# A change to a kernel

A Trainium2 kernel in raw Bass. Each change is traced through the code before it is run; then its result is given, and at the end why.

## The inputs

The reference program's inputs, by name, type and shape:

~~~text
L0_attn_x: float32 [8, 256, 128]
L0_attn_Wz: float32 [128, 128]
L0_attn_bz: float32 [128]
L0_attn_Wza: float32 [128, 128]
L0_attn_bza: float32 [128]
L0_attn_Wy: float32 [128, 128]
L0_attn_by: float32 [128]
L0_attn_Wya: float32 [128, 128]
L0_attn_bya: float32 [128]
L0_attn_norm_w: float32 [128]
L0_attn_lc_re: float32 [128]
L0_attn_lc_im: float32 [128]
L0_ffn_router_w: float32 [8, 128]
L0_ffn_rg: float32 [8, 128, 512]
L0_ffn_ru: float32 [8, 128, 512]
L0_ffn_rd: float32 [8, 512, 128]
L0_ffn_sg: float32 [128, 1024]
L0_ffn_su: float32 [128, 1024]
L0_ffn_sd: float32 [1024, 128]
L1_attn_W_attn: float32 [128, 384]
L1_attn_b_attn: float32 [384]
L1_attn_W_proj: float32 [128, 128]
L1_attn_b_proj: float32 [128]
L1_ffn_w1_w: float32 [512, 128]
L1_ffn_w1_s: float32 [512]
L1_ffn_w2_w: float32 [512, 128]
L1_ffn_w2_s: float32 [512]
L1_ffn_h1_w: float32 [512, 512]
L1_ffn_h1_s: float32 [512]
L1_ffn_h2_w: float32 [512, 512]
L1_ffn_h2_s: float32 [512]
L1_ffn_w3_w: float32 [128, 512]
L1_ffn_w3_s: float32 [128]
L2_attn_w_r: float32 [128, 128]
L2_attn_w_k: float32 [128, 128]
L2_attn_w_v: float32 [128, 128]
L2_attn_w_g: float32 [128, 128]
L2_attn_w_o: float32 [128, 128]
L2_attn_time_maa_k: float32 [128]
L2_attn_time_maa_v: float32 [128]
L2_attn_time_maa_r: float32 [128]
L2_attn_time_maa_g: float32 [128]
L2_attn_time_decay: float32 [16]
L2_attn_time_faaaa: float32 [16]
L2_attn_ln_g: float32 [128]
L2_attn_ln_b: float32 [128]
L2_ffn_wg_red: float32 [16, 128]
L2_ffn_wg: float32 [8, 16]
L2_ffn_w1: float32 [8, 128, 512]
L2_ffn_b1: float32 [8, 512]
L2_ffn_w2: float32 [8, 512, 128]
L2_ffn_b2: float32 [8, 128]
L3_attn_W: float32 [128, 384]
L3_ffn_w_gate: float32 [128, 8]
L3_ffn_w1: float32 [8, 128, 256]
L3_ffn_w3: float32 [8, 128, 256]
L3_ffn_w2: float32 [8, 256, 128]
~~~

## The kernel

This version passes the check below. Parts that the changes do not touch are left out, as marked.

~~~python
import math
from contextlib import ExitStack
import concourse.bass as bass
from concourse import mybir
F32 = mybir.dt.float32
BF16 = mybir.dt.bfloat16
I32 = mybir.dt.int32
U32 = mybir.dt.uint32
ALU = mybir.AluOpType
ACT = mybir.ActivationFunctionType
AX_X = mybir.AxisListType.X
P = 128
B, SEQ = 8, 256
N = B * SEQ
T = 512
NT = N // T
NTOK = N // P
# ... lines 18 to 20 left out
H, HD = 16, 8
# ... lines 22 to 46 left out
    at, out = 0, {}
# ... lines 48 to 53 left out
class Steps:
    def __init__(self, sem, names, turns=1, base=0):
        self.sem, self.names, self.base = sem, {n: k + 1 for k, n in enumerate(names)}, base
        self.per = len(names)
        self.end = base + turns * self.per
    def at(self, name, turn=0):
        return turn * self.per + (self.base + self.names[name])
    def turn_end(self, turn=0):
        return turn * self.per + (self.base + self.per)
def build(nc, d):
    ctx = ExitStack()
    with ctx:
# ... lines 66 to 75 left out
        wa = sb("wa", [P, 15360])
        wb = sb("wb", [P, 5632])
        work = sb("work", [P, 19968])
        rt = work[:, 10240:11520].rearrange("p (a b) -> p a b", b=NTOK * E)
        ps = ctx.enter_context(nc.psum_tensor("ps", [P, 8, T], F32))
# ... lines 81 to 85 left out
        def colv(name, rows=P):
            a, n = COL_AT[name]
            return cols[0:rows, a:a + n]
        def tab(name, rows=P):
            a, n = TAB_AT[name]
            return tabs[0:rows, a:a + n]
# ... lines 92 to 103 left out
        met = {n: sem(f"met_{n}") for n in ("pe", "act", "dve")}
        passed = {n: [0] for n in met}
        def meet(name, eng):
            passed[name][0] += 1
            eng.drain().then_inc(met[name], 1)
            for other in met:
                if other != name:
                    eng.wait_ge(met[other], passed[name][0])
        s = {}
        started = []
        def steps(key, names, turns=1, after=None):
            if after is None:
                s[key] = Steps(sem(key), names, turns, 1)
                started.append(s[key].sem)
            else:
                s[key] = Steps(s[after].sem, names, turns, s[after].end)
            return s[key]
        for L in range(4):
# ... lines 122 to 131 left out
        def ln_pe(L, eng):
            a, b = s[f"ln{L}_pe1"], s[f"ln{L}_pe2"]
            with eng.Fori(0, NT) as i:
                eng.matmul(bank(i), tab("ones_d"), tile(x, i), start=True, stop=True).then_inc(a.sem, 1)
            with eng.Fori(0, NT) as i:
                q = s[f"ln{L}_act1"]
                eng.wait_ge(q.sem, q.at("sq", i))
                eng.matmul(bank(i + 4), tab("ones_d"), tile(ln_sq, i), start=True, stop=True).then_inc(b.sem, 1)
            meet("pe", eng)
        def ln_dve(L, eng):
            a, b = s[f"ln{L}_dve1"], s[f"ln{L}_dve2"]
            with eng.Fori(0, NT) as i:
                q = s[f"ln{L}_pe1"]
                eng.wait_ge(q.sem, q.at("mean", i))
                eng.tensor_tensor(tile(xn, i), tile(x, i), bank(i), ALU.subtract).then_inc(a.sem, 1)
# ... lines 147 to 172 left out
        a0 = dict(sz=0, zc=2048, zs=4096, h=6144, rs=8192, hc=10240)
# ... lines 174 to 201 left out
                eng.matmul(bank(i), mat("y0"), tile(A0["h2"], i), start=True, stop=True)
# ... lines 203 to 235 left out
        def a0_dve(eng):
            c = s["a0_dve0"]
            eng.tensor_scalar(A0["hc"], tab("nxt_c"), col("lc_re"), None, ALU.mult).then_inc(c.sem, 1)
# ... lines 239 to 247 left out
                eng.scalar_tensor_tensor(out=tile(A0["h2"], i), in0=bank(i), scalar=col("bz"),
                                         in1=tile(A0["sz"], i), op0=ALU.add, op1=ALU.mult).then_inc(st.sem, 1)
# ... lines 250 to 274 left out
                eng.scalar_tensor_tensor(out=tile(A0["h2"], i), in0=tile(A0["h"], i), scalar=col("norm_w"),
                                         in1=tile(A0["rs"], i), op0=ALU.mult, op1=ALU.mult)\
# ... lines 277 to 290 left out
        rk = sb("rk", [P, 12, NTOK])
# ... lines 292 to 303 left out
        NTILES = {2: 24, 3: 39}
        assert NTILES[2] >= (N + E * (P - 1)) // P and NTILES[3] >= (2 * N + E * (P - 1)) // P
        SLOTS = {0: E * CAP, 2: (NTILES[2] + 3) * P, 3: (NTILES[3] + 3) * P}
        xg = {L: nc.dram_tensor(f"xg{L}", (SLOTS[L], P), F32, kind="Internal").ap() for L in SLOTS}
        yg = {L: nc.dram_tensor(f"yg{L}", (SLOTS[L] + P if L == 0 else NTILES[L] * P, P), F32, kind="Internal").ap()
# ... lines 309 to 313 left out
        GOT = {0: work[:, 14336:18432], 2: wa[:, 0:2048], 3: wa[:, 0:4096]}
# ... lines 315 to 338 left out
        for L in (0, 2, 3):
# ... lines 340 to 342 left out
        TW = P + E
# ... lines 344 to 346 left out
        def r_pe(L, eng):
# ... lines 348 to 356 left out
            for g in range(6):
                for n, t in enumerate(group(g)):
                    xt = xn[:, t * P:(t + 1) * P]
                    eng.matmul(ps[:, g, n * TW:n * TW + P], xt, ident, start=True, stop=True)
                    mm = eng.matmul(ps[:, g, n * TW + P:(n + 1) * TW], xt, rw, start=True, stop=True)
                mm.then_inc(st.sem, 1)
# ... lines 363 to 463 left out
                did(eng.tensor_tensor(c["st"], c["end"], c["nt"], ALU.subtract), "st")
                did(eng.tensor_scalar(c["base"], c["st"], float(P), -1.0, ALU.mult, ALU.add), "base")
# ... lines 466 to 505 left out
        def gather(L, eng):
            rows = yg[L].shape[0]
            if L == 0:
                eng.wait_ge(yg0_stored, 16 * NCH0)
            else:
                for k in range(3):
                    eng.wait_ge(s[f"x{L}_stored{k}"].sem, 16 * TURNS[L] + 1)
            for k in range(CH[L]):
                for t in range(NTOK):
                    eng.indirect_dma_start(GOT[L][:, k * N + t * P:k * N + (t + 1) * P], None, yg[L],
                                           bass.IndirectOffsetOnAxis(ap=slots[:, k, t:t + 1], axis=0),
                                           bounds_check=rows - 1, oob_is_err=False).then_inc(gathered[L], 16)
        for L in (0, 2, 3):
# ... lines 519 to 521 left out
        def b_act(L, eng):
            st = s[f"b{L}_act"]
            eng.wait_ge(gathered[L], 16 * NTOK * CH[L])
            for t in range(NTOK):
                g = GOT[L][:, t * P:(t + 1) * P]
                eng.activation(g, g, ACT.Copy, scale=Q["w1"][:, t:t + 1]).then_inc(st.sem, 1)
# ... lines 528 to 542 left out
        def b_pe(L, eng):
            st, ac, dv = s[f"b{L}_pe"], s[f"b{L}_act"], s[f"b{L}_dve"]
            for t in range(NTOK):
# ... lines 546 to 549 left out
                mm = eng.transpose(ps[:, t // 4, (t % 4) * P:(t % 4 + 1) * P], GOT[L][:, t * P:(t + 1) * P], ident)
                if t % 4 == 3:
                    mm.then_inc(st.sem, 1)
# ... lines 553 to 564 left out
        def sf0_pe(eng):
            st, dv = s["sf0_pe"], s["sf0_dve"]
            with eng.Fori(0, NT) as i:
                for k in range(NS + 2):
# ... lines 569 to 574 left out
                    if k >= 2:
                        j = k - 2
                        if j == 0:
                            eng.wait_ge(dv.sem, i * dv.per + dv.base)
# ... lines 579 to 637 left out
        def ef0_pe(eng):
            st, ac, dv = s["ef0_pe"], s["ef0_act"], s["ef0_dve"]
            def turn_tiles(c, src, name):
                for n in range(4):
                    a = c * T + n * P
                    mm = eng.transpose(ps[:, 6 + c % 2, n * P:(n + 1) * P], src[:, a:a + P], ident)
                mm.then_inc(st.sem, 1)
# ... lines 645 to 674 left out
        def ef0_act(eng):
            st, pe, dv = s["ef0_act"], s["ef0_pe"], s["ef0_dve"]
            for c in range(NCH0):
                eng.wait_ge(pe.sem, pe.at(f"in{c}"))
                eng.activation(xgT[:, c * T:(c + 1) * T], bank(6 + c % 2), ACT.Copy).then_inc(st.sem, 1)
            for k in range(NK0 + 3):
# ... lines 681 to 685 left out
                for c in outs0.get(k, []):
                    eng.wait_ge(pe.sem, pe.at(f"out{c}"))
                    eng.activation(xin0[:, c * T:(c + 1) * T], bank(6 + c % 2), ACT.Copy).then_inc(st.sem, 1)
# ... lines 689 to 704 left out
        TURNS = {2: NTILES[2] // 3, 3: NTILES[3] // 3}
# ... lines 706 to 713 left out
        x_in = [work[:, 18688 + k * P:18688 + (k + 1) * P] for k in range(3)]
        x_out = [work[:, 19072 + k * P:19072 + (k + 1) * P] for k in range(3)]
        x_b1 = [work[:, 11400 + k * 4:11404 + k * 4] for k in range(3)]
        T_BANK, Y_BANK = [0, 6, 7], [4, 5, 4]
        XO = ["g0", "g1", "y0", "g2", "y1", "y2"]
# ... lines 719 to 731 stand in the diff
            return [v % E, v // E % E, v // (E * E)]
        def weights_at(L, e):
            return e * EW[L] + EBASE[L]
        def x_sync(L, eng):
            pe, tn, dv = s[f"x{L}_pe"], s[f"x{L}_turned"], s[f"x{L}_dve"]
            ld = [s[f"x{L}_loaded{k}"].sem for k in range(3)]
            sd = [s[f"x{L}_stored{k}"].sem for k in range(3)]
            def load(t, k):
                eng.dma_start(x_in[k], xg[L][bass.ds(t * P, P), :]).then_inc(ld[k], 16)
            def store(t, k):
                eng.dma_start(yg[L][bass.ds(t * P, P), :], x_out[k]).then_inc(sd[k], 16)
# ... lines 743 to 746 left out
                eng.wait_ge(tn.sem, tn.at(f"t{k}"))
                load(3 + k, k)
            with eng.Fori(0, TURNS[L] - 1) as i:
                for k in range(3):
                    eng.wait_ge(dv.sem, dv.at(f"y{k}", i))
# ... lines 752 to 760 stand in the diff
            nb = NBX[L]
            def turn(k, j):
                eng.wait_ge(ld[k], j * 16 + 17)
                eng.transpose(ps[:, T_BANK[k], 0:P], x_in[k], ident).then_inc(tn.sem, 1)
            def first(k, i):
                eng.wait_ge(rd.sem, rd.at(f"r{k}", i))
                for n in range(4):
                    mm = eng.matmul(ps[:, 1 + k, n * P:(n + 1) * P], x_w[k][:, n * P:(n + 1) * P], x_T[k],
                                    start=True, stop=True)
                mm.then_inc(st.sem, 1)
            def second(k, i, at):
                q, nm = (ac, f"a{k}") if L == 2 else (dv, f"h{k}")
                eng.wait_ge(ld_w23, 16)
                eng.wait_ge(q.sem, q.at(nm, i))
                eng.wait_ge(dv.sem, dv.at("y0", i) if k == 2 else i * dv.per + dv.base)
                for n in range(nb):
                    mm = eng.matmul(ps[:, Y_BANK[k], 0:P], x_h[k][:, n * P:(n + 1) * P],
                                    wa[:, bass.ds(at + 512 + n * P, P)], start=(n == 0), stop=(n == nb - 1))
                mm.then_inc(st.sem, 1)
            for k in range(3):
                turn(k, 0)
            with eng.Fori(0, TURNS[L]) as i:
# ... lines 783 to 787 left out
                first(2, i)
                second(1, i, at[1])
                turn(1, i + 1)
                turn(2, i + 1)
# ... lines 792 to 798 stand in the diff
                    eng.wait_ge(pe.sem, pe.at(f"g{k}", i))
                    if L == 2:
                        for n in range(4):
                            a = eng.activation(x_h[k][:, n * P:(n + 1) * P], ps[:, 1 + k, n * P:(n + 1) * P],
                                               ACT.Gelu, bias=x_b1[k][:, n:n + 1])
# ... lines 804 to 809 stand in the diff
            sd = [s[f"x{L}_stored{k}"].sem for k in range(3)]
            def fetch(k, j, e, last=None):
                eng.wait_ge(tn.sem, tn.at(f"t{k}", j))
                eng.tensor_copy(x_w[k], wa[:, bass.ds(weights_at(L, e), 512)])
                if L == 2:
                    b = COL_AT["b1_2"][0]
                    if last is not None:
# ... lines 817 to 822 stand in the diff
                   .then_inc(st.sem, 1)
            def result(k, i, e):
                eng.wait_ge(sd[k], i * 16 + 1)
                eng.wait_ge(pe.sem, pe.at(f"y{k}", i))
                if L == 2:
                    eng.tensor_tensor(x_out[k], ps[:, Y_BANK[k], 0:P], wa[:, bass.ds(weights_at(L, e) + 2 * HID2, P)], ALU.add)\
# ... lines 829 to 832 left out
            for k, e in enumerate(experts_of(eng, 0)):
                fetch(k, 0, e)
            with eng.Fori(0, TURNS[L]) as i:
                here = experts_of(eng, i) if L == 2 else [None] * 3
                ahead = experts_of(eng, i + 1)
                if L == 3:
                    hidden(0, i)
# ... lines 840 to 849 stand in the diff
        VP = 16 * 136
        q1, k1, v1 = [work[:, k * N:(k + 1) * N] for k in range(3)]
        y1 = q1
        PR = 9 * HD
        qpk = [wa[0:PR, k * 4096:k * 4096 + 2048].bitcast(BF16).rearrange("p (h t) -> p h t", h=H) for k in range(2)]
        kpk = [wa[0:PR, k * 4096 + 2048:(k + 1) * 4096].bitcast(BF16).rearrange("p (h t) -> p h t", h=H)
# ... lines 856 to 860 left out
        p1 = [wa[:, 8192 + k * 1024:8192 + (k + 1) * 1024] for k in range(2)]
        pT = [wa[:, 10240 + k * 384:10240 + (k + 1) * 384] for k in range(3)]
        nmx = wa[:, 11392:11392 + 64]
        den1 = wa[:, 11456:11456 + 64]
        den_all = wa[:, 11520:11520 + 256]
        rden_all = wa[:, 11776:11776 + 256]
        rT = wa[0:16, 12032:12032 + 2048]
# ... lines 868 to 871 left out
        parts1["k"] = [wa[:, 12288 + k * 1024:12288 + (k + 1) * 1024].bitcast(BF16) for k in range(3)]
        pd1 = {nm: nc.dram_tensor(f"parts1_{nm}", (n, HD, H, N), BF16, kind="Internal").ap()
               for nm, n in (("q", 5), ("k", 3))}
        parts_out, v_zeroed = sem("parts_out"), sem("v_zeroed")
        packed1 = [f"c1_packed{a}" for a in range(2)]
        for nm in packed1:
            steps(nm, ["l"])
        assert o <= 19968
# ... lines 880 to 882 left out
        steps("p1_dve", ["q", "k", "qr", "kr", "qs", "ks"], NT, "p1_dve0")
        steps("p1_dve_v", ["v"], NT, "p1_dve")
        steps("p1_act", ["q1", "k1", "q2", "k2", "q3", "k3"], NT)
        def p1_pe(eng):
# ... lines 887 to 889 left out
            with eng.Fori(0, NT) as i:
                eng.matmul(bank(i), mat("q1"), tile(xn, i), start=True, stop=True).then_inc(st.sem, 1)
                eng.matmul(bank(i + 4), mat("k1"), tile(xn, i), start=True, stop=True).then_inc(st.sem, 1)
            for i in range(NT):
                eng.wait_ge(dv.sem, dv.at("q", i))
                for t in range(4 * i, 4 * i + 4):
                    mm = eng.matmul(ps[:, i, (t % 4) * P:(t % 4 + 1) * P], xn[:, t * P:(t + 1) * P], mat("v1"),
                                    start=True, stop=True)
                mm.then_inc(s["p1_pe_v"].sem, 1)
            meet("pe", eng)
        def p1_act(eng):
            st, dv = s["p1_act"], s["p1_dve"]
            with eng.Fori(0, NT) as i:
                for n, src in enumerate(("", "r", "s")):
                    for m, t in (("q", q1), ("k", k1)):
                        eng.wait_ge(dv.sem, dv.at(m + src, i))
                        eng.activation(tile(parts1[m][n], i), tile(t, i), ACT.Copy).then_inc(st.sem, 1)
            meet("act", eng)
        def p1_dve(eng):
            st, dz = s["p1_dve"], s["p1_dve0"]
            pe, ac = s["p1_pe"], s["p1_act"]
            for n, m in enumerate("qk"):
                w, b, bs_ = mat(m + "1"), col("b" + m), col(f"b{m}s")
                eng.tensor_tensor(rot[n], mat(m + "s1"), tab(f"sin{m}_row"), ALU.mult).then_inc(dz.sem, 1)
                eng.tensor_tensor(w, w, tab(f"cos{m}_row"), ALU.mult).then_inc(dz.sem, 1)
                eng.wait_ge(dz.sem, dz.at(m + "cos"))
                eng.tensor_tensor(w, w, rot[n], ALU.add).then_inc(dz.sem, 1)
                eng.tensor_scalar(bs_, bs_, tab("sin" + m), None, ALU.mult).then_inc(dz.sem, 1)
# ... lines 918 to 931 left out
            for i in range(NT):
                eng.wait_ge(pv.sem, pv.at("v", i))
                eng.tensor_copy(v1[:, i * T:(i + 1) * T], bank(i)).then_inc(sv.sem, 1)
            meet("dve", eng)
        def c1_sync(eng):
# ... lines 937 to 940 left out
            def pack(b, a):
                for r in range(3):
                    rows = slice(r * 3 * HD, (r + 1) * 3 * HD)
                    eng.dma_start(qpk[a][rows], pd1["q"][r:r + 3, :, :, bass.ds(b * SEQ, SEQ)]
                                  .rearrange("j d h t -> (j d) h t")).then_inc(s[packed1[a]].sem, 16)
                    eng.dma_start(kpk[a][rows], pd1["k"][0:3, :, :, bass.ds(b * SEQ, SEQ)]
                                  .rearrange("j d h t -> (j d) h t")).then_inc(s[packed1[a]].sem, 16)
# ... lines 948 to 989 left out
        def c1_pe(eng):
            st, dv, ac = s["c1_pe"], s["c1_dve"], s["c1_act"]
            with eng.Fori(0, B // 2) as i:
                for a in range(2):
                    pk = s[packed1[a]].sem
                    def S(n):
                        u, w = n // 3, n % 3
                        bk = ps[:, n % 4, :]
                        if n == 0:
                            eng.wait_ge(pk, i * 96 + 97)
                        if n >= 4:
                            m = n - 4
                            hl = 4 * (m // 3) + (3 if m % 3 == 0 else 2 * (m % 3) - 1)
                            eng.wait_ge(ac.sem, ac.at(f"{a}e{0 if m % 3 == 0 else 1}_{hl}", i))
                        if w == 0:
                            eng.matmul(bk.rearrange("p (h k) -> p h k", h=4), identb,
                                       causalb.rearrange("p (o k) -> p o k", o=1).broadcast_to([P, 4, P]),
                                       start=True, stop=False, skip_group_check=True)
                            for h in range(4 * u, 4 * u + 4):
                                mm = eng.matmul(bk[:, (h % 4) * P:(h % 4 + 1) * P], qpk[a][:, h, 0:P],
                                                kpk[a][:, h, 0:P], start=False, stop=(h % 4 == 3),
                                                skip_group_check=True)
                        else:
                            h0 = 4 * u + 2 * (w - 1)
                            o2 = bk.rearrange("p (h k) -> p h k", h=2)
                            eng.matmul(o2[:, :, P:SEQ], identb,
                                       causalb.rearrange("p (o k) -> p o k", o=1).broadcast_to([P, 2, P]),
                                       start=True, stop=False, skip_group_check=True)
                            for h in (h0, h0 + 1):
                                mm = eng.matmul(o2[:, h - h0, :], qpk[a][:, h, P:SEQ], kpk[a][:, h, :],
                                                start=False, stop=(h > h0), skip_group_check=True)
                        mm.then_inc(st.sem, 1)
# ... lines 1022 to 1032 left out
                    def pv(h):
                        eng.wait_ge(dv.sem, dv.at(f"{a}c{h}", i))
                        if h == 0 and a == 0:
                            eng.wait_ge(ac.sem, i * ac.per + ac.base)
# ... lines 1037 to 1039 left out
                        eng.matmul(yy[:, P:SEQ], vpad[a][1][:, h * P:(h + 1) * P], pT[h % 3][:, SEQ:SEQ + P],
                                   start=False, stop=(h == H - 1), skip_group_check=True).then_inc(st.sem, 1)
# ... lines 1042 to 1051 left out
        def c1_act(eng):
            st, pe, dv = s["c1_act"], s["c1_pe"], s["c1_dve"]
            eng.preload_act_table(ACT.Exp)
            with eng.Fori(0, B // 2) as i:
                for a in range(2):
# ... lines 1057 to 1075 left out
                    eng.wait_ge(pe.sem, pe.at(f"{a}Y{H - 1}", i))
# ... lines 1077 to 1079 left out
        def c1_dve(eng):
            st, pe, ac = s["c1_dve"], s["c1_pe"], s["c1_act"]
            eng.wait_ge(v_zeroed, 4)
            with eng.Fori(0, B // 2) as i:
                for a in range(2):
# ... lines 1085 to 1089 left out
                    def mx(n):
                        u, w = n // 3, n % 3
                        eng.wait_ge(pe.sem, pe.at(f"{a}S{n}", i))
# ... lines 1093 to 1096 left out
                        else:
                            h0 = 32 * a + 16 + 4 * u + 2 * (w - 1)
# ... lines 1099 to 1102 left out
                    for h in range(H):
                        eng.wait_ge(pe.sem, pe.at(f"{a}T{h}", i))
                        if h >= 3:
                            eng.wait_ge(pe.sem, pe.at(f"{a}Y{h - 3}", i))
# ... lines 1107 to 1109 left out
                    eng.wait_ge(ac.sem, ac.at(f"{a}e1_{H - 1}", i))
# ... lines 1111 to 1119 left out
        def o1_pe(eng):
            dz = s["o1_dve0"]
            eng.wait_ge(dz.sem, dz.at("rden"))
            for t in range(NTOK):
                mm = eng.transpose(ps[0:16, 4 + t // 4, (t % 4) * P:(t % 4 + 1) * P],
                                   rden_all[:, t * H:(t + 1) * H], ident)
            mm.then_inc(s["o1_pe0"].sem, 1)
# ... lines 1127 to 1136 left out
        def o1_dve(eng):
# ... lines 1138 to 1143 left out
            with eng.Fori(0, NT) as i:
                q = s["o1_pe"]
                eng.wait_ge(q.sem, q.at("bc", i))
                eng.tensor_tensor(tile(y1, i), tile(y1, i), bank(i), ALU.mult).then_inc(st.sem, 1)
                eng.wait_ge(st.sem, st.at("y", i))
                eng.tensor_scalar(tile(y1, i), tile(y1, i), col("bv"), None, ALU.add).then_inc(st.sem, 1)
# ... lines 1150 to 1158 left out
        at = 0
        for nm, n in (("w1", 512), ("w2", 512), ("h1", 2048), ("h2", 2048), ("w3", 512)):
# ... lines 1161 to 1172 left out
        def g1_pe(eng):
            st, dv = s["g1_pe_a"], s["g1_dve_a"]
            eng.wait_ge(ld_w1, 16)
            with eng.Fori(0, NT) as i:
                for j in range(4):
                    if j >= 2:
                        eng.wait_ge(dv.sem, dv.at(f"h{j - 2}", i))
                    else:
                        eng.wait_ge(dv.sem, i * dv.per + dv.base)
# ... lines 1182 to 1185 left out
            for nm, src, key, akey in (("h1", ha, "g1_pe_b", "g1_act_b"), ("h2", hb, "g1_pe_c", "g1_act_c")):
                st, ac = s[key], s[akey]
                with eng.Fori(0, NT) as i:
                    if nm == "h1":
                        eng.wait_ge(dv.sem, dv.turn_end(i))
                    else:
                        pa = s["g1_act_b"]
                        eng.wait_ge(pa.sem, pa.turn_end(i))
                    for o in range(4):
                        eng.wait_ge(ac.sem, i * ac.per + (ac.base - ac.per + o + 1))
                        for k in range(4):
                            mm = eng.matmul(bank(4 + o), tern[nm][:, k * 512 + o * P:k * 512 + (o + 1) * P],
                                            tile(src[k], i), start=(k == 0), stop=(k == 3))
                        mm.then_inc(st.sem, 1)
            st, ac, dv = s["g1_pe_d"], s["g1_act_c"], s["g1_dve_d"]
            with eng.Fori(0, NT) as i:
                eng.wait_ge(ac.sem, ac.turn_end(i))
                for k in range(4):
                    mm = eng.matmul(bank(i), tern["w3"][:, k * P:(k + 1) * P], tile(ha[k], i),
                                    start=(k == 0), stop=(k == 3))
                mm.then_inc(st.sem, 1)
            meet("pe", eng)
        def g1_act(eng):
            st, pe, dv = s["g1_act_a"], s["g1_pe_a"], s["g1_dve_a"]
            eng.preload_act_table(ACT.Silu)
            with eng.Fori(0, NT) as i:
                for j in range(4):
# ... lines 1213 to 1215 left out
                    else:
                        eng.wait_ge(dv.sem, i * dv.per + dv.base)
# ... lines 1218 to 1226 left out
        def g1_dve(eng):
# ... lines 1228 to 1234 left out
            st, pe = s["g1_dve_d"], s["g1_pe_d"]
            with eng.Fori(0, NT) as i:
                eng.wait_ge(pe.sem, pe.at("y", i))
                eng.scalar_tensor_tensor(out=tile(x, i), in0=bank(i), scalar=col("w3_s"), in1=tile(x, i),
                                         op0=ALU.mult, op1=ALU.add).then_inc(st.sem, 1)
# ... lines 1240 to 1249 stand in the diff
        wkt = wb[:, 2048:2064]
        wbt = wb[:, 2064:2192]
        lam = wb[:, 2192:2192 + 16]
        lamc = wb[:, 2208:2209]
        expo = wb[:, 2216:2232]
        g2 = wb[:, 2304:4352]
        steps("t2_act0", ["lam", "lamc", "wk", "wb"] + [f"d{h}" for h in range(H)])
        steps("t2_dve0", ["lamm", "lamcm", "ex"] + [f"m{h}" for h in range(H)] + [f"u{h}" for h in range(H)]
# ... lines 1258 to 1268 left out
        steps("p2_pe_k", ["k0", "k1", "s0"], 1, "p2_pe_v")
        def t2_act(eng):
# ... lines 1271 to 1275 left out
            eng.activation(wbt, tab("iota_q"), ACT.Exp, scale=lamc).then_inc(st.sem, 1)
            for h in range(H):
                eng.activation(decay[:, h * P:(h + 1) * P], tab("lag"), ACT.Exp, scale=lam[:, h:h + 1])\
                   .then_inc(st.sem, 1)
        def t2_dve(eng):
# ... lines 1281 to 1285 left out
            eng.tensor_scalar(expo, lam, tab("rev_j"), None, ALU.mult).then_inc(st.sem, 1)
            for h in range(H):
                dh = decay[:, h * P:(h + 1) * P]
                eng.wait_ge(ac.sem, ac.at(f"d{h}"))
                eng.tensor_tensor(dh, dh, tab("before"), ALU.mult).then_inc(st.sem, 1)
            for h in range(H):
                dh = decay[:, h * P:(h + 1) * P]
# ... lines 1293 to 1295 left out
            eng.wait_ge(st.sem, st.at(f"u{H - 1}"))
        def p2_pe(eng):
# ... lines 1298 to 1300 left out
            with eng.Fori(0, NT) as i:
                eng.wait_ge(d1.sem, i * d1.per + d1.base)
                eng.matmul(bank(0), mat("r2"), tile(mix["r"], i), start=True, stop=True).then_inc(st.sem, 1)
                eng.matmul(bank(1), mat("k2"), tile(mix["k"], i), start=True, stop=True).then_inc(st.sem, 1)
                eng.wait_ge(ac.sem, i * ac.per + ac.base)
                eng.matmul(bank(2), mat("g2"), tile(mix["g"], i), start=True, stop=True).then_inc(st.sem, 1)
            sv = s["p2_pe_v"]
            for t in range(NTOK):
                mm = eng.matmul(ps[:, 4 + t // 4, (t % 4) * P:(t % 4 + 1) * P], mix["v"][:, t * P:(t + 1) * P],
                                mat("v2"), start=True, stop=True)
                if t % 4 == 3:
                    mm.then_inc(sv.sem, 1)
            sk = s["p2_pe_k"]
            eng.wait_ge(d1.sem, d1.end)
            for b in range(B):
                mm = eng.matmul(ps[:, b // 4, (b % 4) * P:(b % 4 + 1) * P], mix["k"][:, b * SEQ:b * SEQ + P],
                                mat("k2"), start=True, stop=True)
                if b % 4 == 3:
                    mm.then_inc(sk.sem, 1)
# ... lines 1320 to 1322 left out
            for b in range(B):
                mm = eng.matmul(ps[:, 2 + b // 4, (b % 4) * P:(b % 4 + 1) * P], kw[:, b * P:(b + 1) * P],
                                v2[:, b * SEQ:b * SEQ + P], start=True, stop=True)
            mm.then_inc(sk.sem, 1)
# ... lines 1327 to 1336 left out
        def p2_dve(eng):
# ... lines 1338 to 1340 left out
            eng.tensor_tensor(d3[:, :, 1:SEQ], x3[:, :, 0:SEQ - 1], x3[:, :, 1:SEQ], ALU.subtract)\
# ... lines 1342 to 1348 left out
            with eng.Fori(0, NT) as i:
                eng.wait_ge(pe.sem, pe.at("r", i))
                eng.tensor_copy(tile(r2, i), bank(0)).then_inc(d1.sem, 1)
                eng.wait_ge(pe.sem, pe.at("k", i))
                eng.tensor_copy(tile(k2, i), bank(1)).then_inc(d1.sem, 1)
            pv, d2 = s["p2_pe_v"], s["p2_dve2"]
            for i in range(NT):
                eng.wait_ge(pv.sem, pv.at("v", i))
                eng.tensor_copy(v2[:, i * T:(i + 1) * T], bank(4 + i)).then_inc(d2.sem, 1)
            pk, d3s = s["p2_pe_k"], s["p2_dve3"]
            wk = wkt.rearrange("p (o h c) -> p o h c", o=1, c=1).broadcast_to([P, 4, H, HD])
            for n in range(2):
                eng.wait_ge(pk.sem, pk.at(f"k{n}"))
                eng.tensor_tensor(kw[:, n * T:(n + 1) * T].rearrange("p (b h c) -> p b h c", h=H, c=HD),
                                  bank(n).rearrange("p (b h c) -> p b h c", h=H, c=HD), wk, ALU.mult)\
                   .then_inc(d3s.sem, 1)
            eng.wait_ge(pk.sem, pk.at("s0"))
            same = tab("grp").rearrange("p (o c) -> p o c", o=1).broadcast_to([P, 4, P])
            for n in range(2):
                eng.scalar_tensor_tensor(out=s0[:, n * T:(n + 1) * T].rearrange("p (b c) -> p b c", c=P),
                                         in0=bank(2 + n).rearrange("p (b c) -> p b c", c=P), scalar=float(HD),
# ... lines 1370 to 1436 stand in the diff
        rwb = work[:, 12288:13312]
        steps("o2_dve0", ["rw", "x0", "x1"])
        steps("o2_dve1", ["c"], NT, "o2_dve0")
        steps("o2_dve2", ["n", "b", "g"], NT, "o2_dve1")
# ... lines 1441 to 1448 left out
        def o2_pe(eng):
            dz = s["o2_dve0"]
            eng.wait_ge(dz.sem, dz.at("rw"))
            for b in range(B):
                mm = eng.matmul(ps[:, b // 4, (b % 4) * P:(b % 4 + 1) * P], s0[:, b * P:(b + 1) * P],
                                rwb[:, b * P:(b + 1) * P], start=True, stop=True)
            mm.then_inc(s["o2_pe0"].sem, 1)
            eng.wait_ge(dz.sem, dz.at("x1"))
            with eng.Fori(0, NT) as i:
                eng.matmul(bank(i), tab("grp"), tile(y2q, i), start=True, stop=True).then_inc(s["o2_pe1"].sem, 1)
            with eng.Fori(0, NT) as i:
                q = s["o2_act1"]
                eng.wait_ge(q.sem, q.at("sq", i))
                eng.matmul(bank(i + 4), tab("grp"), tile(gn["q"], i), start=True, stop=True)\
# ... lines 1463 to 1486 left out
        def o2_dve(eng):
            st = s["o2_dve0"]
            r3 = r2.rearrange("p (b t) -> p b t", t=SEQ)
# ... lines 1490 to 1519 left out
        q3, k3, v3 = [work[:, k * N:(k + 1) * N] for k in range(3)]
# ... lines 1521 to 1525 left out
        def p3_pe(eng):
            st, dv = s["p3_pe"], s["p3_dve"]
            with eng.Fori(0, NT) as i:
                eng.wait_ge(dv.sem, i * dv.per + dv.base)
                eng.matmul(bank(0), mat("q3"), tile(xn, i), start=True, stop=True).then_inc(st.sem, 1)
                eng.matmul(bank(1), mat("k3"), tile(xn, i), start=True, stop=True).then_inc(st.sem, 1)
            for t in range(NTOK):
                mm = eng.matmul(ps[:, 4 + t // 4, (t % 4) * P:(t % 4 + 1) * P], xn[:, t * P:(t + 1) * P], mat("v3"),
                                start=True, stop=True)
                if t % 4 == 3:
                    mm.then_inc(s["p3_pe_v"].sem, 1)
            meet("pe", eng)
        def p3_dve(eng):
            st, pe = s["p3_dve"], s["p3_pe"]
            with eng.Fori(0, NT) as i:
                for nm, dst, k in (("q", q3, 0), ("k", k3, 1)):
                    eng.wait_ge(pe.sem, pe.at(nm, i))
# ... lines 1543 to 1555 left out
            steps(f"c3{half}_pe", [f"{a}{w}" for a in range(2) for w in ("S", "o")], B // 4, prev("pe"))
# ... lines 1557 to 1560 left out
        def c3_pe(half, eng):
            st, dv, ac = s[f"c3{half}_pe"], s[f"c3{half}_dve"], s[f"c3{half}_act"]
            with eng.Fori(0, B // 4) as i:
                for a in range(2):
                    b = i * 2 + a + half * (B // 2)
                    eng.wait_ge(ac.sem, ac.at(f"{a}k", i))
                    eng.wait_ge(dv.sem, i * dv.per + dv.base)
                    for c in range(2):
                        mm = eng.matmul(ps[:, a, c * SEQ:(c + 1) * SEQ], kst3[a][:, c * P:(c + 1) * P],
                                        q3[:, bass.ds(b * SEQ, SEQ)], start=True, stop=True)
                    mm.then_inc(st.sem, 1)
                    eng.wait_ge(dv.sem, dv.at(f"{a}v1", i))
                    for c in range(2):
                        mm = eng.matmul(ps[:, 2 + a, 0:SEQ], vs3[a][:, c * P:(c + 1) * P],
                                        pr3[a][:, c * SEQ:(c + 1) * SEQ], start=(c == 0), stop=(c == 1))
                    mm.then_inc(st.sem, 1)
            meet("pe", eng)
        def c3_act(half, eng):
            st, dv, pe = s[f"c3{half}_act"], s[f"c3{half}_dve"], s[f"c3{half}_pe"]
            eng.preload_act_table(ACT.Exp)
            with eng.Fori(0, B // 4) as i:
                for a in range(2):
                    eng.wait_ge(pe.sem, i * pe.per + pe.base)
                    eng.activation(kst3[a], k3[:, bass.ds((i * 2 + a + half * (B // 2)) * SEQ, SEQ)], ACT.Copy).then_inc(st.sem, 1)
# ... lines 1585 to 1590 left out
        def c3_dve(half, eng):
            st, pe, ac = s[f"c3{half}_dve"], s[f"c3{half}_pe"], s[f"c3{half}_act"]
            with eng.Fori(0, B // 4) as i:
                for a in range(2):
                    b = i * 2 + a + half * (B // 2)
                    eng.wait_ge(pe.sem, pe.at(f"{a}S", i))
# ... lines 1597 to 1603 left out
                    for c in range(2):
                        eng.tensor_scalar(vs3[a][:, c * P:(c + 1) * P], v3[:, bass.ds(b * SEQ + c * P, P)],
                                          sm3[a][:, 6 + c:7 + c], None, ALU.mult).then_inc(st.sem, 1)
                    eng.wait_ge(pe.sem, pe.at(f"{a}o", i))
                    xt = x[:, bass.ds(b * SEQ, SEQ)]
                    eng.tensor_tensor(xt, xt, ps[:, 2 + a, 0:SEQ], ALU.add).then_inc(st.sem, 1)
            meet("dve", eng)
        PHASES = ["ln0", "r0", "sf0", "ef0", "a0", "b0", "ln1", "p1", "c1", "o1", "g1", "ln2", "r2", "p2", "x2", "c2", "o2", "b2",
                  "ln3", "r3", "p3", "c3 first half", "x3", "c3 second half", "b3"]
        WA_FREE = PHASES.index("o1") + 2
        ALL = len(PHASES) + 1
# ... lines 1615 to 1622 left out
        def _(eng):
# ... lines 1624 to 1631 left out
            eng.dma_start(wa[:, :], d["w0"]).then_inc(ld_w0, 16)
            eng.dma_start(wb[:, :], d["w1"]).then_inc(ld_w1, 16)
            clear(2, eng)
            clear(3, eng)
            ef0_sync(eng)
            c1_sync(eng)
            for n in met:
# ... lines 1639 to 1644 stand in the diff
            eng.dma_start(d["out"], x[:, :]).then_inc(stored, 16)
            eng.wait_ge(stored, 16)
        @block.gpsimd
        def _(eng):
            eng.memset(zeros[:, :], 0.0).then_inc(zeros_made, 1)
            for q in started:
                eng.sem_inc(q, 1)
            for k, v in enumerate(EPSV):
# ... lines 1653 to 1658 left out
            for n in met:
                eng.wait_ge(met[n], PHASES.index("b0") + 2)
# ... lines 1661 to 1801 left out
def kernel(**inputs):
# ... lines 1803 to 1818 left out
    def rows(v, n):
# ... lines 1820 to 1860 left out
~~~

## The check

Each version is built for the chip and then run in the instruction-level simulator with its race detector on. The run must end, and the outputs must be finite and agree with the reference within bounds. A version can fail by a data race, a semaphore race, a deadlock, NaN or inf, wrong values, a read of memory that it has not written, or a refusal by the build. The simulator fills memory that was never written with NaN and refuses most reads of bytes that still belong to an earlier tile.

## Change 1, to the kernel above

~~~diff
--- before.py
+++ after.py
@@ -719,13 +719,32 @@
         for L in (2, 3):
             steps(f"x{L}_pe", XO, TURNS[L])
             steps(f"x{L}_turned", ["t0", "t1", "t2"], TURNS[L] + 1)
-            steps(f"x{L}_act", ["a0", "a1", "a2"], TURNS[L])
+            steps(f"x{L}_act", ["a0", "a1", "a2"] if L == 3 else ["a0", "r1", "k1", "a1", "r2", "k2", "a2", "r3", "k3"],
+                  TURNS[L])
             steps(f"x{L}_ready", ["r0", "r1", "r2"], TURNS[L] + 1)
-            steps(f"x{L}_dve", (["h0", "h1"] if L == 3 else []) + ["y0"] + (["h2"] if L == 3 else []) + ["y1", "y2"],
-                  TURNS[L])
+            steps(f"x{L}_dve", ["h0", "h1", "y0", "h2", "y1", "y2"] if L == 3
+                  else ["y0", "r1", "k1", "y1", "r2", "k2", "y2"], TURNS[L])
             for k in range(3):
                 steps(f"x{L}_loaded{k}", ["l"] * 1)
                 steps(f"x{L}_stored{k}", ["l"] * 1)
+        assert TURNS[2] == B
+        parts2 = wb[:, 4352:5120].bitcast(BF16).rearrange("p (m n t) -> p m n t", m=2, n=3)
+        left2 = wb[:, 5120:5376]
+        pd2 = {nm: nc.dram_tensor(f"parts2_{nm}", (n, HD, H, N), BF16, kind="Internal").ap()
+               for nm, n in (("r", 5), ("k", 3))}
+        steps("parts2_out", ["l"])
+        def part2(eng, n, m, i):
+            seq = bass.ds(i * SEQ, SEQ)
+            src = work[:, bass.ds(i * SEQ + 2048 * m, SEQ)] if m or n == 0 else left2
+            return eng.activation(parts2[:, m, n, :], src, ACT.Copy)
+        def parts2_sync(eng, i):
+            ac = s["x2_act"]
+            eng.wait_ge(ac.sem, ac.at("k3", i))
+            for m, nm in enumerate("rk"):
+                for lo, hi in (((0, 3), (3, 5)) if m == 0 else ((0, 3),)):
+                    for n in range(lo, hi):
+                        eng.dma_start(pd2[nm][n].rearrange("d h t -> h d t")[:, :, bass.ds(i * SEQ, SEQ)],
+                                      parts2[:, m, n % 3, :]).then_inc(s["parts2_out"].sem, 16)
         def experts_of(eng, j):
             v = eng.value_load(etab[0:1, bass.ds(j, 1) if not isinstance(j, int) else slice(j, j + 1)],
                                min_val=0, max_val=E ** 3 - 1)
@@ -752,9 +771,13 @@
                     store(i * 3 + k, k)
                     eng.wait_ge(tn.sem, tn.at(f"t{k}", i + 1))
                     load(i * 3 + 6 + k, k)
+                if L == 2:
+                    parts2_sync(eng, i)
             for k in range(3):
                 eng.wait_ge(dv.sem, dv.at(f"y{k}", TURNS[L] - 1))
                 store((TURNS[L] - 1) * 3 + k, k)
+            if L == 2:
+                parts2_sync(eng, TURNS[L] - 1)
         def x_pe(L, eng):
             st, tn, ac, rd, dv = [s[f"x{L}_{n}"] for n in ("pe", "turned", "act", "ready", "dve")]
             ld = [s[f"x{L}_loaded{k}"].sem for k in range(3)]
@@ -792,7 +815,7 @@
                 second(2, i, at[2])
             meet("pe", eng)
         def x_act(L, eng):
-            st, pe = s[f"x{L}_act"], s[f"x{L}_pe"]
+            st, pe, dv = s[f"x{L}_act"], s[f"x{L}_pe"], s[f"x{L}_dve"]
             eng.preload_act_table(ACT.Gelu if L == 2 else ACT.Silu)
             with eng.Fori(0, TURNS[L]) as i:
                 for k in range(3):
@@ -804,6 +827,14 @@
                     else:
                         a = eng.activation(x_sg[k], ps[:, 1 + k, 0:2 * P], ACT.Silu)
                     a.then_inc(st.sem, 1)
+                    if L == 2:
+                        if k == 0:
+                            po = s["parts2_out"]
+                            eng.wait_ge(po.sem, i * 128 + 1)
+                        else:
+                            eng.wait_ge(dv.sem, dv.at(f"k{k}", i))
+                        for m in range(2):
+                            part2(eng, k, m, i).then_inc(st.sem, 1)
             meet("act", eng)
         def x_dve(L, eng):
             st, pe, ac, tn, rd = [s[f"x{L}_{n}"] for n in ("dve", "pe", "act", "turned", "ready")]
@@ -817,6 +848,12 @@
                         eng.wait_ge(ac.sem, ac.at(f"a{k}", last))
                     eng.tensor_copy(x_b1[k], cols[:, bass.ds(e * 4 + b, 4)])
                 eng.tensor_copy(x_T[k], ps[:, T_BANK[k], 0:P]).then_inc(rd.sem, 1)
+            def less_part(n, i):
+                eng.wait_ge(ac.sem, ac.at(f"k{n + 1}", i))
+                r_, k_ = [work[:, bass.ds(i * SEQ + 2048 * m, SEQ)] for m in range(2)]
+                eng.tensor_tensor(left2, r_ if n == 0 else left2, parts2[:, 0, n, :], ALU.subtract)\
+                   .then_inc(st.sem, 1)
+                eng.tensor_tensor(k_, k_, parts2[:, 1, n, :], ALU.subtract).then_inc(st.sem, 1)
             def hidden(k, i):
                 eng.wait_ge(ac.sem, ac.at(f"a{k}", i))
                 eng.tensor_tensor(x_h[k][:, 0:2 * P], x_sg[k], ps[:, 1 + k, 2 * P:4 * P], ALU.mult)\
@@ -840,10 +877,14 @@
                     hidden(1, i)
                 result(0, i, here[0])
                 fetch(0, i + 1, ahead[0], i)
+                if L == 2:
+                    less_part(0, i)
                 if L == 3:
                     hidden(2, i)
                 result(1, i, here[1])
                 fetch(1, i + 1, ahead[1], i)
+                if L == 2:
+                    less_part(1, i)
                 fetch(2, i + 1, ahead[2], i)
                 result(2, i, here[2])
             meet("dve", eng)
@@ -1240,10 +1281,10 @@
             meet("dve", eng)
         r2, k2, v2 = [work[:, k * N:(k + 1) * N] for k in range(3)]
         y2 = r2
-        rpad = [work[:, 6144 + k * 4096:6144 + (k + 1) * 4096] for k in range(1)] * 2
+        pk2 = [mem[0:PR, :].bitcast(BF16).rearrange("p (m h t) -> p m h t", m=2, h=H)
+               for mem in (work[:, 6144:10240], wa[:, 2048:6144])]
         vp2 = [work[:, 10240 + c * VP:10240 + (c + 1) * VP] for c in range(2)]
         decay = work[:, 14592:14592 + 2048]
-        kst = work[:, 16640:16640 + SEQ]
         aT = [work[:, 16896 + k * 512:16896 + (k + 1) * 512] for k in range(3)]
         kw = wb[:, 0:1024]
         s0 = wb[:, 1024:2048]
@@ -1370,67 +1411,98 @@
                                          in1=same, op0=ALU.mult, op1=ALU.mult).then_inc(d3s.sem, 1)
             meet("dve", eng)
         steps("c2_dve0", ["z0", "z1"])
-        steps("c2_dve", ["ks"] + [f"rp{h}" for h in range(H)] + ["v0", "v1"] + [f"a{n}" for n in range(8)], B, "c2_dve0")
-        steps("c2_act", ["y"], B)
-        steps("c2_pe", [f"S{n}" for n in range(3)] + [x_ for n in range(8) for x_ in
-              ([f"S{n + 3}"] if n + 3 < 8 else []) + [f"Y{n}"]], B)
+        steps("c2_dve", [f"{a}{n}" for a in range(2) for n in
+              ["v0"] + [f"a{n}" for n in range(4)] + ["v1"] + [f"a{n}" for n in range(4, 8)]], B // 2, "c2_dve0")
+        steps("c2_act", ["0y", "1y"], B // 2)
+        steps("c2_pe", [f"{a}{n}" for a in range(2) for n in [f"S{n}" for n in range(3)] + [x_ for n in range(8)
+              for x_ in ([f"S{n + 3}"] if n + 3 < 8 else []) + [f"Y{n}"]]], B // 2)
+        for a in range(2):
+            steps(f"c2_packed{a}", ["l"])
+        def c2_sync(eng):
+            pe = s["c2_pe"]
+            def pack(b, a):
+                for r in range(3):
+                    rows = slice(r * 3 * HD, (r + 1) * 3 * HD)
+                    for m, src in enumerate((pd2["r"][r:r + 3], pd2["k"][0:3])):
+                        eng.dma_start(pk2[a][rows, m], src[:, :, :, bass.ds(b * SEQ, SEQ)]
+                                      .rearrange("j d h t -> (j d) h t")).then_inc(s[f"c2_packed{a}"].sem, 16)
+            for n in met:
+                eng.wait_ge(met[n], PHASES.index("x2") + 2)
+            eng.wait_ge(s["parts2_out"].sem, 128 * B + 1)
+            pack(0, 0)
+            pack(1, 1)
+            with eng.Fori(0, B // 2 - 1) as i:
+                for a in range(2):
+                    eng.wait_ge(pe.sem, pe.at(f"{a}S7", i))
+                    pack(i * 2 + 2 + a, a)
         def c2_pe(eng):
             st, dv, ac = s["c2_pe"], s["c2_dve"], s["c2_act"]
-            rp = rpad[0].rearrange("p (h q) -> p h q", h=H)
-            eng.wait_ge(dv.sem, dv.base)
-            with eng.Fori(0, B) as b:
-                def S(n):
+            with eng.Fori(0, B // 2) as i:
+                def S(a, n):
                     c, u = n // 4, n % 4
-                    eng.wait_ge(dv.sem, dv.at(f"rp{4 * u + 3}", b))
+                    if n == 0:
+                        eng.wait_ge(s[f"c2_packed{a}"].sem, i * 96 + 97)
                     if n >= 4:
-                        eng.wait_ge(dv.sem, dv.at(f"a{n - 4}", b))
-                    eng.matmul(ps[:, n % 4, :].rearrange("p (h q) -> p h q", h=4), kst[:, c * P:(c + 1) * P],
-                               rp[:, 4 * u:4 * u + 4, c * P:(c + 1) * P], start=True, stop=True).then_inc(st.sem, 1)
-                def Y(n):
+                        eng.wait_ge(dv.sem, dv.at(f"{a}a{n - 4}", i))
+                    elif a == 1:
+                        eng.wait_ge(dv.sem, dv.at(f"0a{n + 4}", i))
+                    else:
+                        eng.wait_ge(dv.sem, i * dv.per + dv.base)
+                    for h in range(4 * u, 4 * u + 4):
+                        mm = eng.matmul(ps[:, n % 4, (h % 4) * P:(h % 4 + 1) * P],
+                                        pk2[a][:, 1, h, c * P:(c + 1) * P], pk2[a][:, 0, h, c * P:(c + 1) * P],
+                                        start=(h % 4 == 0), stop=(h % 4 == 3), skip_group_check=True)
+                    mm.then_inc(st.sem, 1)
+                def Y(a, n):
                     c, u = n // 4, n % 4
-                    eng.wait_ge(dv.sem, dv.at(f"a{n}", b))
                     if n == 0:
-                        eng.wait_ge(ac.sem, b * ac.per + ac.base)
+                        eng.wait_ge(ac.sem, i * ac.per + ac.base)
+                    eng.wait_ge(dv.sem, dv.at(f"{a}a{n}", i))
                     for h in range(4 * u, 4 * u + 4):
-                        mm = eng.matmul(ps[:, 4, c * P:(c + 1) * P], vp2[c][:, h * P:(h + 1) * P],
+                        mm = eng.matmul(ps[:, 4 + a, c * P:(c + 1) * P], vp2[c][:, h * P:(h + 1) * P],
                                         aT[n % 3][:, (h % 4) * P:(h % 4 + 1) * P],
                                         start=(h == 0), stop=(h == H - 1), skip_group_check=True)
                     mm.then_inc(st.sem, 1)
-                for n in range(3):
-                    S(n)
-                for n in range(8):
-                    if n + 3 < 8:
-                        S(n + 3)
-                    Y(n)
+                for a in range(2):
+                    for n in range(3):
+                        S(a, n)
+                    for n in range(8):
+                        if n + 3 < 8:
+                            S(a, n + 3)
+                        Y(a, n)
             meet("pe", eng)
         def c2_act(eng):
             st, pe = s["c2_act"], s["c2_pe"]
-            with eng.Fori(0, B) as b:
-                eng.wait_ge(pe.sem, pe.turn_end(b))
-                eng.activation(y2q[:, bass.ds(b * SEQ, SEQ)], ps[:, 4, 0:SEQ], ACT.Copy).then_inc(st.sem, 1)
+            with eng.Fori(0, B // 2) as i:
+                for a in range(2):
+                    eng.wait_ge(pe.sem, pe.at(f"{a}Y7", i))
+                    eng.activation(y2q[:, bass.ds((i * 2 + a) * SEQ, SEQ)], ps[:, 4 + a, 0:SEQ], ACT.Copy)\
+                       .then_inc(st.sem, 1)
             meet("act", eng)
         def c2_dve(eng):
             z, st, pe = s["c2_dve0"], s["c2_dve"], s["c2_pe"]
             for c in range(2):
                 eng.memset(vp2[c], 0.0).then_inc(z.sem, 1)
             eng.wait_ge(z.sem, z.end)
-            with eng.Fori(0, B) as b:
-                eng.wait_ge(pe.sem, b * pe.per + pe.base)
-                eng.tensor_copy(kst, k2[:, bass.ds(b * SEQ, SEQ)]).then_inc(st.sem, 1)
-                for h in range(H):
-                    eng.tensor_scalar(rpad[0][:, h * SEQ:(h + 1) * SEQ], r2[:, bass.ds(b * SEQ, SEQ)],
-                                      tab("hmask")[:, h:h + 1], None, ALU.mult).then_inc(st.sem, 1)
-                for c in range(2):
-                    eng.tensor_copy(vp2[c].rearrange("p (h c) -> p h c", c=136)[:, :, 0:HD],
-                                    v2[:, bass.ds(b * SEQ + c * P, P)].rearrange("p (h c) -> p h c", c=HD))\
-                       .then_inc(st.sem, 1)
-                for n in range(8):
-                    u = n % 4
-                    eng.wait_ge(pe.sem, pe.at(f"S{n}", b))
-                    if n >= 3:
-                        eng.wait_ge(pe.sem, pe.at(f"Y{n - 3}", b))
-                    eng.tensor_tensor(aT[n % 3], ps[:, n % 4, :], decay[:, u * 4 * P:(u + 1) * 4 * P], ALU.mult)\
-                       .then_inc(st.sem, 1)
+            with eng.Fori(0, B // 2) as i:
+                for a in range(2):
+                    for n in range(8):
+                        c, u = n // 4, n % 4
+                        if u == 0:
+                            if a:
+                                eng.wait_ge(pe.sem, pe.at(f"0Y{n + 3}", i))
+                            else:
+                                eng.wait_ge(pe.sem, i * pe.per + pe.base)
+                            eng.tensor_copy(vp2[c].rearrange("p (h c) -> p h c", c=136)[:, :, 0:HD],
+                                            v2[:, bass.ds((i * 2 + a) * SEQ + c * P, P)]
+                                            .rearrange("p (h c) -> p h c", c=HD)).then_inc(st.sem, 1)
+                        eng.wait_ge(pe.sem, pe.at(f"{a}S{n}", i))
+                        if n >= 3:
+                            eng.wait_ge(pe.sem, pe.at(f"{a}Y{n - 3}", i))
+                        elif a:
+                            eng.wait_ge(pe.sem, pe.at(f"0Y{[6, 7, 7][n]}", i))
+                        eng.tensor_tensor(aT[n % 3], ps[:, n % 4, :], decay[:, u * 4 * P:(u + 1) * 4 * P], ALU.mult)\
+                           .then_inc(st.sem, 1)
             meet("dve", eng)
         y2q = k2
         gn = {"c": work[:, 6144:8192], "q": work[:, 8192:10240], "r": work[:, 10240:12288]}
@@ -1639,6 +1711,7 @@
                 eng.wait_ge(met[n], WA_FREE)
             eng.dma_start(wa[:, :], d["w23"]).then_inc(ld_w23, 16)
             x_sync(2, eng)
+            c2_sync(eng)
             x_sync(3, eng)
             for n in met:
                 eng.wait_ge(met[n], ALL)
~~~

### Trace

1. Hunks in order.
   - Step lists: `x2_act` grows to 9 names a turn, `x2_dve` to 7. New are `parts2` (wb 4352:5120 as bf16 [128,2,3,256]), `left2` (wb 5120:5376), the DRAM tensors `pd2`, the semaphore `parts2_out`, and the helpers `part2` and `parts2_sync`.
   - `x_sync`: `parts2_sync` is called once per turn and once after the loop.
   - `x_act`: for L == 2 it adds two Copy activations after each `a{k}`.
   - `x_dve`: adds `less_part(0, i)` and `less_part(1, i)`.
   - `rpad` and `kst` go; `pk2` comes, over work 6144:10240 and wa 2048:6144, 72 rows.
   - c2 is rewritten on all engines with two sequences per turn, `c2_sync` and the semaphores `c2_packed0/1`. Banks are 0-3 for S and 4-5 for Y.
   - The sync block calls `c2_sync` between the two `x_sync` calls.

2. Do the increments match the x2 names? ACT per k: gelu, `a.then_inc`, then m = 0, 1. That gives a0,r1,k1,a1,r2,k2,a2,r3,k3, as listed. DVE: `result(0)` y0, `less_part(0)` r1,k1, `result(1)` y1, `less_part(1)` r2,k2, `result(2)` y2. Fetches increment `rd` only. The lists match. The PE wait `i * dv.per + dv.base` follows the new `per`.

3. Store counts. `parts2_sync` issues r 0..4 (as 3+2) and k 0..2, so 8 DMAs, 128 per turn. ACT waits `i * 128 + 1`: 1 at i=0 (the start increment), 129 at i=1, 897 at i=7. Each equals the sum of everything issued up to then, because turn i's stores follow `k3` of turn i. The Trainium skill's warning on DMAs sharing a semaphore concerns partial counts; here no later DMA can fill one. The final wait `128 * B + 1` is 1025, after turns 0..6 in the loop and 7 after it; `TURNS[2]` is 24//3 = 8.

4. Is `parts2` overwritten under a reader? Part 0 of turn i is written after the stores of i-1 landed, and DVE's read in `less_part(0, i-1)` precedes `k1` of i-1, which ACT already awaited before part 1. Part 1's DVE read precedes `k2`, awaited before part 2. Part 2 has no DVE reader. The order holds.

5. `left2` and k2. For n=0 DVE waits ACT `k1`, writes `left2 = r - part0` and updates k in place. ACT waits `dv.at("k1", i)`, which counts r1 also, then reads `left2` and k. DVE's second subtraction waits `ac.at("k2", i)`, which itself follows DVE's k1, so the same-engine read after write has a semaphore chain. The next turn's `left2` write waits k1 of i+1, after r3 of turn i on ACT. r2 itself stays intact for o2's `r3 = r2...`. k2 is consumed, but its printed later use is as `y2q`.

6. Could x2 cycle? ACT turn i part 0 needs the stores of i-1; SP issues them after `y2` of i-1, `t2` of i and `k3` of i-1. PE's `turn(2, i)` lies in turn i-1, and y2 of i-1 needs a2 of i-1, which needs k2 of i-1 on DVE. DVE's `less_part(1, i-1)` stands after `fetch(1, i, ...)`, whose load was issued by SP in turn i-2 (or in the prologue). `fetch(2, i+1, ..., i)` waits a2 of i, and ACT gets there once DVE's earlier `less_part(1)` is done and PE issued g2, which sits before y1. Everything points backward. At the last turn DVE fetches turn 8, whose load SP issued at i=6, before `parts2_sync` for 6. No cycle.

7. What does a pack deliver? Row r*24 + j*8 + d holds r-part r+j and k-part j. With stored parts 3 and 4 taken from `n % 3` = 0 and 1, the pairs are (0,0),(1,1),(2,2); (1,0),(2,1),(0,2); (2,0),(0,1),(1,2). That is all nine, once each. Partition h*8+d of `parts2` goes to `[h, d]` of the view; pack reads `(j d) h t`. The store pairs a [16,8,256] view with a [128,256] source; the element order agrees, and p1's corresponding store lines are left out.

8. Storage of `pk2`. 2*16*256 bf16 is 4096 fp32 columns, matching both slices. All 72 rows are written by the three row groups. In wa: the `NTILES` assert with 24 and 39 fits E = 8; L2 experts span 512+512+128 = 1152, L3 768, and 8*1920 = 15360. `GOT[2]` at wa 0:2048 is filled while L3 weights must live, so L2 weights sit low, up to 9216, and 2048:6144 is free after x2. `c2_sync` waits for every `met` at x2's end. The gather ends at 2048. Work 6144:10240 was `rpad`. Whether wb 4352:5376 is otherwise live during x2 rests on left-out lines for `x_w`, `x_T`, `x_h`; the printed users end at 4352 (`g2`), and g1's ternaries are past.

9. Pack counts: 6 DMAs, 96; PE waits `i * 96 + 97`: 97, 193, ..., 385. Repacks wait `{a}S7` of turn i, the last read of `pk2[a]`, and i = 0..2 pack sequences 2..7. Exact.

10. S banks. `start=(h % 4 == 0)` clears the bank's bits; the PSUM page of the Trainium skill says later matmuls then overwrite clear columns, so the four heads are independent. Bank reuse: a=0, n<4 waits the whole previous DVE turn; a=1 waits `0a{n+4}`, the reader of that bank; n>=4 waits `a{n-4}`. First trip: `dv.base` = 3, both memsets.

11. Y, `vp2`, `aT`. PE Y waits `a{n}`, counted after v0 or v1. Bank 4+a was read by ACT in the previous turn; the n==0 wait `i * 2 + 1` covers both. DVE a=1: v0 waits 0Y3, v1 waits 0Y7. aT[0] was last read by 0Y6, aT[1] by 0Y7, aT[2] by 0Y5 under a 0Y7 wait. At a=0 the wait `i * pe.per + pe.base` covers all. The second start in bank 4+a (n=4) clears bits, and half c=0 keeps its data.

12. c2 cycle? PE S(1,0) waits 0a4, S(1,3) waits 0a7. DVE's 1v0 waits 0Y3 and 1a0 waits 1S0, which PE issues after 0Y7. PE `1S4` waits 1a0, after `1Y0`. Name order for PE (S0-2, S3,Y0,...,S7,Y4..Y7) matches issue. Runs through.

13. Operand legality: bf16 by bf16 matmul, K=72, N=128, fp32 PSUM. DVE subtraction mixes fp32 and bf16 in SBUF, both at partition 0. ACT Copy sits in every table set by the Trainium skill, so Gelu stays loaded.

14. No fault found. The riskiest access is ACT overwriting `parts2` while stores still read it, closed by `eng.wait_ge(po.sem, i * 128 + 1)`. What remains is the unseen occupancy of wb above 4352 and builder limits. The forecast is a pass.

Verdict before the run: it passes the check (chance of passing: 82 in 100).

### Result

The version passed the check.

## Why change 1 passed

A near version failed with a data race:

~~~text
RaceCondition: Single-core race (core 0)
READ(work) without proper synchronization with prior op WRITE(work) which is DVE instruction #784, but this READ is only synchronized with DVE instructions through #783. The current op is SDMA packets on HWDGE queue of SP (qSPDynamicHW) engines 0,1,2,3,4,5,6,7,8,9,10,11,12,13,14,15 (#229 on engine 0).
Prior Instruction I-6926 : DVE Memset wait:S[met_act]>=16 out=[dt.float32@work_set+10240:[[19968, 128], [1, 2176]]] mode=Const constant=0  update:S[c2_dve0]++1
[cut]
~~~

From that version to this one:

~~~diff
--- before.py
+++ after.py
@@ -729,6 +729,6 @@
                 steps(f"x{L}_stored{k}", ["l"] * 1)
         assert TURNS[2] == B
-        parts2 = work[:, 12000:12768].bitcast(BF16).rearrange("p (m n t) -> p m n t", m=2, n=3)
-        left2 = work[:, 12800:13056]
+        parts2 = wb[:, 4352:5120].bitcast(BF16).rearrange("p (m n t) -> p m n t", m=2, n=3)
+        left2 = wb[:, 5120:5376]
         pd2 = {nm: nc.dram_tensor(f"parts2_{nm}", (n, HD, H, N), BF16, kind="Internal").ap()
                for nm, n in (("r", 5), ("k", 3))}
~~~

The easiest place to break was the end of phase x2. SP's final `parts2_sync(eng, TURNS[L] - 1)` starts eight DMAs that read `parts2`, and they can still be running when c2 begins. `meet` joins only "pe", "act" and "dve". The landing of those stores is awaited by SP itself, in `eng.wait_ge(s["parts2_out"].sem, 128 * B + 1)`. DVE in c2 waits on no store before `eng.memset(vp2[c], 0.0)`.

The near version shows this. Its `parts2` was `work[:, 12000:12768]`; `vp2[0]` is `work[:, 10240:12416]`, since `VP = 16 * 136` is 2176. Columns 12000 to 12415 are shared. The message names the DVE Memset at work+10240, 2176 wide, waiting only on `met_act`, and an SP DMA reading `work`. That read is a last-turn `parts2` store: the repair moves only `parts2` and `left2`, no printed DMA reads `left2`, the stores of earlier turns are awaited by `i * 128 + 1`, and the other printed DMA read of `work` in x2, `x_out`, starts at column 19072.

The line that holds is `parts2 = wb[:, 4352:5120]`: no printed c2 instruction writes those columns. Within x2, `eng.wait_ge(po.sem, i * 128 + 1)` guards reuse between turns. The deciding rule, that a meeting of engines by `meet` does not wait for a DMA that SP issued and none of them has waited for, is read from `meet` and the message.

On a chip. No chip run of this version is shown, and a pass in the simulator leaves that open.

The trace in hindsight. The trace cleared reuse between turns in steps 3 and 4, which is real. It never asked whether the last turn's stores outlive x2's `meet`. Step 14's "riskiest access", closed by `i * 128 + 1`, has no next trip after turn 7.

Step 6 is false twice. "a2 of i-1, which needs k2 of i-1 on DVE": on ACT, a2 comes before the wait for k2, so it needs only k1. "once DVE's earlier less_part(1) is done": `less_part(0, i)` is enough. Its no-cycle finding survives.

Step 8 left the occupancy of wb above 4352 to left-out lines and inferred the L2 weight placement; step 7 rested on left-out p1 stores. The pass settles these for the simulator.

To carry over. When a DMA issued by SP near a phase's end reads a staging buffer, and the phase barrier joins only compute engines, check whether a next-phase write touches those columns; if one does, a wait by the writing engine on the DMA's own semaphore for its full count, or on a signal sent after such a wait, orders it.
